# A change to a kernel

A Trainium2 kernel in raw Bass. Each change is traced through the code before it is run; then its result is given, and at the end why.

## The inputs

From the reference program:

~~~python
kernel_name = 'mk_gnn_resnorm_d4_gnn_r16_9a7dcf'
~~~

The reference program's inputs, by name, type and shape:

~~~text
x: float32 [6250, 128]
src: int32 [100000]
dst: int32 [100000]
edge_attr_128: float32 [100000, 128]
edge_weight: float32 [100000]
L0_gnn_W1: float32 [128, 64]
L0_gnn_b1: float32 [64]
L0_gnn_W2: float32 [64, 128]
L0_gnn_b2: float32 [128]
L1_gnn_W: float32 [128, 128]
L1_gnn_b: float32 [128]
L2_gnn_enc_W: float32 [128, 128]
L2_gnn_enc_b: float32 [128]
L2_gnn_W1: float32 [5, 128, 256]
L2_gnn_b1: float32 [5, 256]
L2_gnn_bn1_g: float32 [5, 256]
L2_gnn_bn1_b: float32 [5, 256]
L2_gnn_W2: float32 [5, 256, 128]
L2_gnn_b2: float32 [5, 128]
L2_gnn_bn_g: float32 [5, 128]
L2_gnn_bn_b: float32 [5, 128]
L3_gnn_Wq1: float32 [128, 128]
L3_gnn_bq1: float32 [128]
L3_gnn_Wk1: float32 [128, 128]
L3_gnn_bk1: float32 [128]
L3_gnn_Wv1: float32 [128, 128]
L3_gnn_bv1: float32 [128]
L3_gnn_We1: float32 [1, 128]
L3_gnn_Ws1: float32 [128, 128]
L3_gnn_bs1: float32 [128]
L3_gnn_Wq2: float32 [128, 128]
L3_gnn_bq2: float32 [128]
L3_gnn_Wk2: float32 [128, 128]
L3_gnn_bk2: float32 [128]
L3_gnn_Wv2: float32 [128, 128]
L3_gnn_bv2: float32 [128]
L3_gnn_We2: float32 [1, 128]
L3_gnn_Ws2: float32 [128, 128]
L3_gnn_bs2: float32 [128]
~~~

## The kernel

This version passes the check below. Parts that the changes do not touch are left out, as marked.

~~~python
import concourse.bass as bass
import concourse.mybir as mybir
from contextlib import ExitStack
F32 = mybir.dt.float32
I32 = mybir.dt.int32
BF16 = mybir.dt.bfloat16
I16 = mybir.dt.int16
U8 = mybir.dt.uint8
ALU = mybir.AluOpType
ACT = mybir.ActivationFunctionType
AX = mybir.AxisListType
P = 128
N, E, D, HID = 6250, 100000, 128, 64
LAYERS, HEADS, HEAD = 5, 4, 32
EDGE_TILES = -(-E // P)
NODE_TILES = -(-N // P)
WINDOWS = NODE_TILES + 1
COLS = WINDOWS * P
GROUP = 4
RING = 4
PAIRS = -(-(EDGE_TILES + NODE_TILES - 1) // (GROUP * RING)) * GROUP * RING
GROUPS = PAIRS // GROUP
ROUNDS = GROUPS // RING
KBLOCKS = -(-(PAIRS + 2 * GROUP) // P)
KCOLS = KBLOCKS * P
CHUNK = 400
# ... lines 27 to 32 stand in the diff
MARCH = LOT + NODE_TILES - 1
LEGS = 8
LEG = MARCH // LEGS
HELD = 4
BUNCH = 3
DRAWS = 6
DEEP = 4
LOOSE = -(-(EDGE_TILES - SHEAVES * LOT + NODE_TILES - 1) // BUNCH)
LBLOCKS = -(-LOOSE * BUNCH // P)
LCOLS = LBLOCKS * P
PLACES = (0, 1, 3, 4, 5, 7)
PER = len(PLACES)
BODY = 2 * PER
LEAD = LOOSE - SHEAVES * PER
QUEUE = SHEAVES * LOT
QBLOCKS = QUEUE // P
assert CANDIDATES - (N - 1) // SPAN >= SHEAVES and SHEAVES % 2 == 0 and QUEUE % P == 0
assert LEAD >= DRAWS - 1 and BODY % DRAWS == 0 and BODY % DEEP == 0 and LCOLS >= (LOOSE + 2) * BUNCH
assert MARCH == LEGS * LEG and LEGS == 8 and LOT == 2 * LEG and HELD == 4
assert (DRAWS + 2 * DEEP) * BUNCH <= 3 * RING * GROUP
BLOCK_STEP = 3 * HID * 2
TILE_STEP = P * 4
UNIT = 8
SHELVES = 4
FILL = 4
AHEAD = 24
BESIDE = 4
TURN = 5
assert 2 * LEAD == (NODE_TILES + 1) // TURN
STEPS = WINDOWS // TURN
SLOTS = 4
assert STEPS % SLOTS == 2
SEQ_ROWS = 32
SPANS = (40, 48, 56, 64)
STARTS = (0, 40, 88, 144)
FRESH = 8
assert sum(SPANS) == GROUPS and all(b == a + FRESH for a, b in zip(SPANS, SPANS[1:]))
FAR = -1.0e30
EPS = 1e-5
CREDIT = 64
PAD_NODE = WINDOWS * P
class Gate:
    def __init__(self, ctx, nc, name, credit=CREDIT):
        self.sem = ctx.enter_context(nc.semaphore(name))
        self.base = credit
        self.credit = credit
    def at(self, n):
        return self.base + n
    def passed(self, n):
        self.base += n
class Ctx:
    pass
def _setup(ctx, nc):
    c = Ctx()
    c.nc = nc
    def sb(name, shape, dt=F32):
        return ctx.enter_context(nc.sbuf_tensor(name, shape, dt))
    c.A = sb("bigA", [P, COLS])
    c.Bwide = sb("bigB", [P, WINDOWS * (D + 2 * HEADS)])
    c.B = c.Bwide[:, 0:COLS]
    c.C = sb("bigC", [P, COLS])
    c.def_at = -(-nc.sbuf_base // 32) * 32
    c.DEF = sb("bigDEF", [P, 3 * COLS])
    c.DE = c.DEF[:, 0:2 * COLS]
    c.F = c.DEF[:, 2 * COLS:3 * COLS]
    c.D = c.DE[:, 0:COLS]
    c.E = c.DE[:, COLS:2 * COLS]
    rings = sb("rings", [P, 3 * RING * GROUP * P])
    c.rings = rings[:, :]
    c.gbuf, c.ebuf, c.sel = (
        rings[:, i * RING * GROUP * P:(i + 1) * RING * GROUP * P].rearrange("p (a b x) -> p a b x", a=RING, b=GROUP)
        for i in range(3))
    c.normal = rings[:, 0:SLOTS * TURN * P]
    c.idx = sb("idx", [P, RING, GROUP], I32)
    c.pick = sb("pick", [P, DRAWS, BUNCH], I32)
    c.pairs = sb("pairs", [P, 3 * KCOLS])
    c.srcK = c.pairs[:, 0:KCOLS].bitcast(I32)
    c.relK = c.pairs[:, KCOLS:2 * KCOLS]
    c.wK = c.pairs[:, 2 * KCOLS:3 * KCOLS]
    rows = sb("rows", [P, 2 * KCOLS], I32)
    c.tRow = rows[0:1, 0:KCOLS]
    c.nRow = rows[0:1, KCOLS:2 * KCOLS]
    c.srcL = c.pairs[:, 0:LCOLS].bitcast(I32)
    c.relL = c.pairs[:, LCOLS:2 * LCOLS]
    c.march = c.pairs[:, 2 * LCOLS:2 * LCOLS + SHEAVES * MARCH].bitcast(I32)
    c.tLoose = rows[0:1, 0:LCOLS]
    c.nLoose = rows[0:1, LCOLS:2 * LCOLS]
    c.bases = rows[:, 2 * LCOLS:2 * LCOLS + SHEAVES]
    c.relS = rows[:, 2 * LCOLS + 32:2 * LCOLS + 32 + QUEUE].bitcast(F32)
    assert 2 * LCOLS + SHEAVES * MARCH <= 3 * KCOLS and 2 * LCOLS + 32 + QUEUE <= 2 * KCOLS
    c.ident = sb("ident", [P, P])
    c.ones = sb("ones", [P, P])
    c.bias = sb("bias", [P, 3 * D + HEADS])
    c.wide_iota = sb("iota", [P, SPAN])
    c.iota = c.wide_iota[:, 0:P]
    c.small = sb("small", [P, 64])
    c.eps = sb("eps", [P, 1])
    c.node = sb("node", [P, NODE_TILES])
    c.stats = sb("stats", [P, 2, (FULL + 1) * 6])
    c.W1g = sb("W1g", [P, HID])
    c.W2g = sb("W2g", [HID, D])
    c.W1T = sb("W1T", [P, D])
    c.encW = sb("encW", [P, D])
    c.W1 = sb("W1", [P, 2 * D])
    c.W2 = sb("W2", [P, 2, D])
    c.W3 = sb("W3", [P, 4 * D + HEADS])
    c.parts = (0, D + HEADS, 2 * D + HEADS, 3 * D + HEADS)
# ... lines 140 to 146 stand in the diff
        c.gates[name] = g
        return g
    c.index = gate("index")
    c.select = gate("select")
    c.joined = gate("joined")
    c.message = gate("message")
    c.product = gate("product")
    c.added = gate("added")
    c.turned = gate("turned")
    c.scored = gate("scored")
    c.centred = gate("centred")
    c.squared = gate("squared")
    c.varied = gate("varied")
    c.rooted = gate("rooted")
    c.chunked = gate("chunked")
    c.meaned = gate("meaned")
    c.small_dve = gate("small_dve")
    c.small_pe = gate("small_pe")
    c.small_pool = gate("small_pool")
    c.tick_pe = gate("tick_pe")
    c.tick_act = gate("tick_act")
    c.tick_dve = gate("tick_dve")
    c.tick_pool = gate("tick_pool")
    c.tick_sp = gate("tick_sp")
    c.staged = gate("staged")
    c.cleared = gate("cleared")
    c.applied = gate("applied")
    c.keyed = gate("keyed")
    c.expanded = gate("expanded")
    c.fed = gate("fed")
    c.counted = gate("counted")
    c.told = gate("told")
    c.high = gate("high")
    c.rest = gate("rest")
    c.middle = gate("middle")
    c.low = gate("low")
    c.near = gate("near")
    c.hot = gate("hot")
    c.spent = gate("spent")
    c.summed = gate("summed")
    c.drawn = gate("drawn")
    c.close = gate("close")
    c.marked = gate("marked")
    c.blended = gate("blended")
    c.scattered = gate("scattered")
    c.lined = gate("lined")
    c.drained = gate("drained")
    c.cleaned = gate("cleaned")
    c.struck = gate("struck")
    c.lumped = gate("lumped")
    c.hotload = [gate(f"hotload{i}", 0) for i in range(HELD)]
    c.steps = [gate(f"steps{i}", 0) for i in range(2)]
    c.fetched = [gate(f"fetched{i}", 0) for i in range(SHELVES)]
    c.stowed = [gate(f"stowed{i}", 0) for i in range(SHELVES)]
    c.drawing = [gate(f"drawing{i}", 0) for i in range(DRAWS)]
    c.sheaf = [gate(f"sheaf{i}", 0) for i in range(2)]
    c.row = [gate(f"row{i}", 0) for i in range(4)]
    c.gathered = [gate(f"gathered{i}", 0) for i in range(RING)]
    c.attrs = [gate(f"attrs{i}", 0) for i in range(RING)]
    c.loaded = gate("loaded", 0)
    c.stored = [gate(f"stored{i}", 0) for i in range(SLOTS)]
    c.spilled = [gate(f"spilled{i}", 0) for i in range(RING)]
    c.moved = gate("moved", 0)
    c.whole = gate("whole")
    c.names = [0]
    def name(what):
        c.names[0] += 1
        return f"{what}_{c.names[0]}"
    c.name = name
    return c
def _hold(eng, gate, n, tick=None):
    v = gate.at(n)
    eng.wait_ge(gate.sem, v)
    if tick is not None and not isinstance(v, int):
# ... lines 221 to 226 stand in the diff
    eng.wait_ge(gate.sem, gate.at(0))
def _start(c, ins):
    nc = c.nc
    c.raw = c.B[:, 1024:1024 + EDGE_TILES].bitcast(I32)
    loads = [
        (c.A[:, :], ins["xT"]),
        (c.W1g[:, :], ins["L0_gnn_W1"]), (c.W2g[:, :], ins["L0_gnn_W2"]), (c.W1T[:, :], ins["L1_W_T"]),
        (c.encW[:, :], ins["L2_gnn_enc_W"]),
        (c.cols[:, 0:ins["cols"].shape[1]], ins["cols"]),
    ]
    for i in (0, 1):
        loads.append((c.We[:, i, :], ins[f"L3_gnn_We{i + 1}"].to_broadcast([P, D])))
    with nc.Block() as block:
        @block.sync
        def _(e):
            e.dma_start(c.raw, ins["dst"].rearrange("t p -> (t p)").rearrange("(a b) -> a b", a=P)
                        ).then_inc(c.loaded.sem, 16)
            c.loaded.passed(16)
            gates = c.stored + c.spilled
            assert len(gates) == len(loads)
            for (dst, src), g in zip(loads, gates):
                e.dma_start(dst, src).then_inc(g.sem, 16)
                g.passed(16)
            e.wait_ge(c.loaded.sem, c.loaded.at(0))
        @block.vector
        def _(e):
            for g in c.gates.values():
                if g.credit:
                    e.sem_inc(g.sem, g.credit)
            e.memset(c.ones[:, :], 1.0)
            e.memset(c.eps[:, :], EPS)
    with nc.Block() as block:
        @block.gpsimd
        def _(e):
            _small(c, e, c.small_pool, 1, lambda: e.iota(
                c.idx[:, :, :].rearrange("p a b -> p (a b)"), [[1, RING * GROUP]], base=0, channel_multiplier=0))
            _small(c, e, c.small_pool, 1, lambda: e.memset(c.ident[:, :], 0.0))
            _small(c, e, c.small_pool, 1, lambda: e.affine_select(
                out=c.ident[:, :], in_=c.ident[:, :], compare_op=ALU.not_equal, fill=1.0, base=0,
                pattern=[[-1, P]], channel_multiplier=1))
            _small(c, e, c.small_pool, 1, lambda: e.iota(c.wide_iota[:, :], [[1, SPAN]], base=0, channel_multiplier=0,
                                                          allow_small_or_imprecise_dtypes=True))
            _small(c, e, c.small_pool, 1, lambda: e.iota(c.node[:, :], [[P, NODE_TILES]], base=0, channel_multiplier=1,
                                                          allow_small_or_imprecise_dtypes=True))
def _walk(c, ins, dram):
    nc = c.nc
    s = c.small
    start, edge_lo, edge_hi, full, steps, ends, shift, number = (
        c.B[:, 64 * i:64 * i + WINDOWS] for i in range(8))
    span = EDGE_TILES // 2
    flat = c.B[:, 2048:2048 + span].bitcast(I16)
    hits = [c.B[:, 3072 + k * 400:3072 + k * 400 + span].bitcast(BF16) for k in range(4)]
    mark = c.B[:, 2560:2560 + WINDOWS].bitcast(BF16)
    began, across = c.B[0:WINDOWS, 2624:2625], c.B[0:WINDOWS, 2632:2632 + WINDOWS]
    whole = c.B[:, 512:512 + 2 * 64].bitcast(I32)
    pair = c.B[:, 704:704 + KBLOCKS]
    node = c.B[:, 720:720 + KBLOCKS]
    edge = c.B[:, 736:736 + KBLOCKS]
    node_i = c.B[:, 752:752 + KBLOCKS].bitcast(I32)
    edge_i = c.B[:, 768:768 + KBLOCKS].bitcast(I32)
    far = c.B[:, 784:784 + KBLOCKS]
    grid = c.C[:, 6000:6000 + KBLOCKS * NODE_TILES].rearrange("p (k n) -> p k n", n=NODE_TILES)
    grid2 = c.C[:, 512:512 + KBLOCKS * NODE_TILES].rearrange("p (k n) -> p k n", n=NODE_TILES)
    c.ends, c.shift, c.number, c.pair, c.edge_i = ends, shift, number, pair, edge_i
    c.grid = grid
    n = NODE_TILES
    with nc.psum_tensor("walk_ps", [P, WINDOWS], F32) as ps, nc.psum_tensor("hits_ps", [P, span], F32) as hits_ps:
        with nc.Block() as block:
            @block.gpsimd
            def _(e):
                e.iota(number, [[1, WINDOWS]], base=0, channel_multiplier=0, allow_small_or_imprecise_dtypes=True)
                e.iota(pair, [[P, KBLOCKS]], base=0, channel_multiplier=1, allow_small_or_imprecise_dtypes=True)
            @block.vector
            def _(e):
                _small(c, e, c.small_dve, 1, lambda: e.memset(mark, 0.0))
                e.memset(mark[:, WINDOWS - 1:WINDOWS], 1.0)
                _small(c, e, c.small_dve, 1, lambda: e.tensor_copy(flat, c.raw))
                for w in range(WINDOWS):
                    e.wait_ge(c.spent.sem, c.spent.at(w - 3))
                    e.tensor_scalar(hits[w % 4], flat, float(P * w), None, ALU.is_lt).then_inc(c.hot.sem, 1)
# ... lines 307 to 460 left out
def _lots(c, ins, dram, attr, sorted_attr):
# ... lines 462 to 466 left out
    begin, span, good, before, base, mine = (B[:, 1280 + 64 * i:1280 + 64 * i + n] for i in range(6))
    begin, span, good, before, base = (t[:, 0:CANDIDATES] for t in (begin, span, good, before, base))
# ... lines 469 to 537 left out
    with counting, nc.psum_tensor(c.name("ends"), [P, 512], F32) as ps, nc.psum_tensor(c.name("count"), [P, 512], F32) as count_ps, \
# ... lines 539 to 687 left out
    with nc.psum_tensor(c.name("rel"), [P, 4, 512], F32) as ps:
        with nc.Block() as block_:
# ... lines 690 to 710 left out
            def _(e):
                e.wait_ge(c.told.sem, c.told.at(1))
                for b, (t, at, count) in enumerate(((wide_d, 0, LBLOCKS), (wide_s, 0, LBLOCKS),
                                                    (wide_d, LBLOCKS, QBLOCKS), (wide_s, LBLOCKS, QBLOCKS))):
                    for k in range(count):
# ... lines 716 to 928 left out
def _shelves(t, at, size, count):
    return [t[:, at + k * size * D:at + (k + 1) * size * D].rearrange("p (a x) -> p a x", x=D) for k in range(count)]
# ... lines 931 to 936 left out
        at, landing = first + k * size + a, c.fetched[b]
# ... lines 938 to 943 left out
def _stow(c, e, first, count, shelves, turns=()):
    for k in range(count):
        b, use = k % len(shelves), k // len(shelves)
        size = shelves[b].shape[1]
        at = first + k * size
# ... lines 949 to 954 left out
    for b in range(min(len(shelves), count)):
        e.wait_ge(c.stowed[b].sem, c.stowed[b].at(16 * len(range(b, count, len(shelves)))))
def _stowed(c, count, shelves, turns=()):
    for b, shelf in enumerate(shelves):
        uses = len(range(b, count, len(shelves)))
# ... lines 960 to 965 left out
class Fill:
    def __init__(self, c, count, shelves):
        self.c, self.count, self.shelves = c, count, shelves
        self.first = c.filled
        c.filled += count * FILL
    def fetch(self, e):
        for k in range(self.count):
            _fetch(self.c, e, self.first, k, self.shelves)
    def stow(self, e):
        _stow(self.c, e, self.first, self.count, self.shelves)
    def done(self):
        _stowed(self.c, self.count, self.shelves)
def _bunch(nc, eng, row, q, top, why, groups=1):
    return nc.values_load_multi_w_load_instructions(
        row[0:1, bass.ds(q * BUNCH, groups * BUNCH)], engines=[eng.engine], min_val=0, max_val=top,
        skip_runtime_bounds_check_because=why)[1]
def _words_one(nc, eng, row, k):
    return nc.values_load_multi_w_load_instructions(
        row[0:1, bass.ds(k, 1)], engines=[eng.engine], min_val=0, max_val=COLS - SPAN,
        skip_runtime_bounds_check_because="clamped when it was made")[1][0]
def _words(nc, eng, row, q, top, why, groups=1):
    return nc.values_load_multi_w_load_instructions(
        row[0:1, bass.ds(q * GROUP, groups * GROUP)], engines=[eng.engine], min_val=0, max_val=top,
        skip_runtime_bounds_check_because=why)[1]
def _nodes(nc, c, eng, q, groups=1):
    return _words(nc, eng, c.nRow, q, WINDOWS - 1, "it counts node tiles", groups)
def _converse(c, table, query, agg, odd, score, spill, dram, x, skip, offset, spare, weights=()):
# ... lines 993 to 1013 left out
    fall, same, factor = flat[:, 808:812], flat[:, 812:816], flat[:, 816:816 + HEADS + 1]
# ... lines 1015 to 1024 left out
        return t.rearrange("p (c j h) -> p j h c", h=HEADS, c=SEQ_ROWS)
    def flags(k):
        return c.F[:, PAIRS * HEADS:PAIRS * HEADS + seq(k) + 2]
    def fresh(k):
        at = PAIRS * HEADS + most + 4
        return c.F[:, at:at + seq(k) + 1]
    def run(k):
        at = PAIRS * HEADS + 2 * most + 5
        return room[:, 0:most] if k == last else c.F[:, at:at + seq(k)]
    def alpha(k):
        return room[:, most:2 * most] if k == last else spare[:, 2048:2048 + seq(k)]
    def told(k):
        return c.F[:, PAIRS * HEADS:PAIRS * HEADS + most] if k == last else spare[:, 1088:1088 + seq(k)]
    def step(k, n):
        return 43 * k + 15 * max(0, k - 1) + n
    def rounds(k):
        return STARTS[k] // RING, (STARTS[k] + SPANS[k]) // RING
    def per_head(row):
        return row.rearrange("a (h x) -> a h x", h=HEADS)
    with nc.psum_tensor(c.name("part"), [P, 2, GROUP, 2 * P], F32) as part, \
            nc.psum_tensor(c.name("turned"), [P, 2, GROUP, P], F32) as turned, \
            nc.psum_tensor(c.name("halves"), [P, 2, 2, 2 * P], F32) as halves, nc.Block() as block:
        soft = halves[:, :, :, :].rearrange("p a b x -> p (a b x)")
        skips = part[:, :, :, :].rearrange("p a b x -> p (a b x)").rearrange("p (k x) -> p k x", k=4)
        @block.sync
        def _(e):
            def store(i, g):
                e.wait_ge(c.gathered[g].sem, c.gathered[g].at(16 * GROUP * (i + 1)))
                e.dma_start(spill[bass.ds(i * RING + g, 1), :, :, :].rearrange("a p r f -> (a p) r f"),
                            gbuf[:, g, :, D:2 * D]).then_inc(c.spilled[g].sem, 16)
            def load(i, g):
                q = i * RING + g
                e.wait_ge(c.blended.sem, c.blended.at(q - 1))
                e.dma_start(value[:, g % 2, :, :], spill[bass.ds(q, 1), :, :, :].rearrange("a p r f -> (a p) r f")
                            ).then_inc(c.attrs[g].sem, 16)
            def bounds(k):
                src = dram.seq[STARTS[k] * GROUP * P:STARTS[k] * GROUP * P + SEQ_ROWS * seq(k)].rearrange(
                    "(c x) -> c x", x=seq(k))
                wide = bass.AP(src.tensor, src.offset, [[seq(k), SEQ_ROWS], [1, seq(k) + 2]])
                for h in range(HEADS):
                    e.dma_start(flags(k)[h * SEQ_ROWS:(h + 1) * SEQ_ROWS, :], wide).then_inc(c.moved.sem, 16)
            _load(c, e, weights)
            bounds(0)
            with _loop(e, *rounds(0)) as i:
                for g in range(RING):
                    store(i, g)
            for k in range(1, last + 1):
                begin, end = rounds(k)
                for n in range(FRESH):
                    store(begin + n // RING, n % RING)
                e.wait_ge(c.lined.sem, c.lined.at(step(k - 1, 8)))
                bounds(k)
                for g in range(RING):
                    e.wait_ge(c.spilled[g].sem, c.spilled[g].at(16 * begin))
                with _loop(e, begin + FRESH // RING, end) as i:
                    for g in range(RING):
                        load(i - SPANS[k] // RING, g)
                        store(i, g)
            for g in range(RING):
                e.wait_ge(c.spilled[g].sem, c.spilled[g].at(16 * ROUNDS))
            e.wait_ge(c.blended.sem, c.blended.at(STARTS[last]))
            e.wait_ge(c.product.sem, c.product.at(GROUPS))
            for g in range(RING):
                e.dma_start(c.gbuf[:, g, :, :], spill[STARTS[last] + g, :, :, :]).then_inc(c.attrs[g].sem, 16)
            if weights:
                e.wait_ge(c.loaded.sem, c.loaded.at(0))
        @block.gpsimd
        def _(e):
            def index(i, g):
                q = i * RING + g
                _hold(e, c.joined, q - RING + 1, c.tick_pool)
                _hold(e, c.spilled[g], 16 * i, c.tick_pool)
                e.tensor_copy(c.idx[:, g, :], c.srcK[:, bass.ds(q * GROUP, GROUP)]).then_inc(c.index.sem, 1)
            index(0, 0)
            with _loop(e, 0, ROUNDS) as i:
                for g in range(RING):
                    _hold(e, c.index, i * RING + g + 1, c.tick_pool)
                    for r in range(GROUP):
                        e.indirect_dma_start(gbuf[:, g, r, :], None, table,
                                             bass.IndirectOffsetOnAxis(ap=c.idx[:, g, r:r + 1], axis=0)
# ... lines 1105 to 1112 stand in the diff
        def _(e):
            def select(q, g):
                e.wait_ge(c.product.sem, c.product.at(q - RING + 1))
                for r in range(GROUP):
                    e.activation(c.sel[:, g, r, :], c.iota[:, :], ACT.Abs,
                                 bias=c.relK[:, bass.ds(q * GROUP + r, 1)], scale=-1.0).then_inc(c.near.sem, 1)
                e.wait_ge(c.near.sem, c.near.at((q + 1) * GROUP))
                e.activation(c.sel[:, g, :, :], c.sel[:, g, :, :], ACT.Relu, bias=c.ones[:, 0:1], scale=-1.0
                             ).then_inc(c.select.sem, 1)
            def look(i, g):
                q = i * RING + g
                _hold(e, c.product, q - 1, c.tick_act)
                e.wait_ge(c.turned.sem, c.turned.at(q + 1))
                e.activation(turn[:, g % 2, :, :], turned[:, g % 2, :, :], ACT.Copy).then_inc(c.message.sem, 1)
                select(q + 2, (g + 2) % RING)
            def draw(q, g):
                e.wait_ge(c.scattered.sem, c.scattered.at(2 * (q - RING + 1)))
                for r in range(GROUP):
                    e.activation(marks[:, g, r, :], c.iota[:, :], ACT.Abs,
                                 bias=c.relK[:, bass.ds(q * GROUP + r, 1)], scale=-1.0).then_inc(c.close.sem, 1)
                e.wait_ge(c.close.sem, c.close.at((q + 2) * (GROUP // 2)))
                e.activation(marks[:, g, :, :], marks[:, g, :, :], ACT.Relu, bias=c.ones[:, 0:1], scale=-1.0
                             ).then_inc(c.drawn.sem, 1)
            def extend(k, q, g):
                e.wait_ge(c.scattered.sem, c.scattered.at(2 * (q - 1)))
                e.copy(msg[:, g % 2, :, D:D + HEADS], lot(score, q)).then_inc(c.expanded.sem, 1)
                e.copy(msg[:, g % 2, :, D + HEADS:cell], lot(told(k), q - STARTS[k])).then_inc(c.expanded.sem, 1)
            def soft_part(k, n):
                if n == 0:
                    e.wait_ge(c.lined.sem, c.lined.at(step(k, 5)))
                    e.copy(alpha(k), soft[:, 0:seq(k)]).then_inc(c.lined.sem, 1)
                if n == 5:
                    e.wait_ge(c.lined.sem, c.lined.at(step(k, 33)))
                    e.activation(alpha(k), alpha(k), ACT.Exp, scale=HEAD ** -0.5).then_inc(c.lined.sem, 1)
                    e.wait_ge(c.lined.sem, c.lined.at(step(k, 35)))
                    for h in range(HEADS):
                        e.copy(by_row(scores(k), k)[:, :, h, :],
                               soft[:, 0:seq(k)].rearrange("p (j h c) -> p j h c", h=HEADS, c=SEQ_ROWS)[:, :, h, :]
                               ).then_inc(c.lined.sem, 1)
                if n == 7 and k > 0:
                    e.wait_ge(c.lined.sem, c.lined.at(step(k, 49)))
                    e.activation(factor[:, 0:HEADS], fall, ACT.Exp, scale=HEAD ** -0.5).then_inc(c.lined.sem, 1)
            def skipped(chunks):
                for n in chunks:
                    e.wait_ge(c.applied.sem, c.applied.at(n + 1))
                    e.activation(skip[:, n * CHUNK:(n + 1) * CHUNK], skips[:, n % 4, 0:CHUNK], ACT.Identity,
                                 bias=offset).then_inc(c.chunked.sem, 1)
            select(0, 0)
            select(1, 1)
            with _loop(e, *rounds(0)) as i:
                for g in range(RING):
                    look(i, g)
            for k in range(1, last + 1):
                begin, end = rounds(k)
                for n in range(FRESH):
                    look(begin + n // RING, n % RING)
                    soft_part(k - 1, n)
                if k == 1:
                    draw(0, 0)
                def steps(i, final):
                    for g in range(RING):
                        q = i * RING + (g - SPANS[k])
                        look(i, g)
                        if not (final and g == RING - 1):
                            extend(k - 1, q + 1, (g + 1) % RING)
                        if g % 2 == 0:
                            draw(q + 2, (g + 2) % RING)
                e.wait_ge(c.lined.sem, c.lined.at(step(k, 0)))
                extend(k - 1, STARTS[k - 1], 0)
                with _loop(e, begin + FRESH // RING, end - 1) as i:
                    steps(i, False)
                steps(end - 1, True)
            soft_part(last, 0)
            skipped(range(CHUNKS // 2))
            skipped(range(CHUNKS // 2, CHUNKS))
            soft_part(last, 5)
            soft_part(last, 7)
        @block.tensor
        def _(e):
            def turned_to(i, g):
# ... lines 1193 to 1602 left out
def _room(c, spare, width):
# ... lines 1604 to 1609 left out
    r.cells = c.DEF[:, COLS:COLS + NODE_TILES * cell].bitcast(U8)
# ... lines 1611 to 1621 left out
    tile, at = BUNCH * P, DRAWS * BUNCH * P
# ... lines 1623 to 1627 left out
def _mixed(c, kind, table, agg, width, dram, room, begin=None, attr=None, weights=(), fresh=False, fill=None):
# ... lines 1629 to 1637 left out
    def q_of(i, n):
        return i * BODY + (LEAD + n)
    def real(i, n):
        return not isinstance(i, int) or q_of(i, n) < LOOSE
    def uses(i, n, ring):
        return (i * (BODY // ring) + ((LEAD + n) // ring + 1)) * (16 * BUNCH)
    def draw(n):
        return (LEAD + n) % DRAWS
    def deep(n):
        return (LEAD + n) % DEEP
# ... lines 1648 to 1672 left out
    def piece(t):
        count = min(TURN, NODE_TILES - t * TURN)
        return room.table[:, t * TURN * 3 * width:(t * TURN + count) * 3 * width].rearrange(
            "p (a j f) -> p a j f", j=3, f=width)
    def staged(t):
        count = min(TURN, NODE_TILES - t * TURN)
        return room.stage[t % shelves][:, 0:count * width].rearrange("p (t f) -> p t f", f=width)
    with ExitStack() as ctx:
# ... lines 1681 to 1684 left out
        bank_bytes = wide[:, :].bitcast(U8)
# ... lines 1686 to 1688 left out
        def _(e):
            def load_row(t):
                e.wait_ge(c.low.sem, c.low.at(t + 1 - shelves))
                count = min(TURN, NODE_TILES - t * TURN)
                e.dma_start(staged(t), rows[t:t + 1, :, 0:count, :].rearrange("a p t f -> (a p) t f")
# ... lines 1694 to 1699 left out
                    e.dma_start(ebuf[:, deep(n), r, :], attr[0][bass.ds(tile[r], 1), :, :].rearrange(
                        "a p f -> (a p) f")).then_inc(c.attrs[deep(n)].sem, 16)
            def load_sheaf(i, h):
                _hold(e, c.struck, lots(i, h, 0) - batches, c.tick_sp)
                e.dma_start(room.msg[h], attr[1][bass.ds(i * 2 + h, 1), :, :, :].rearrange("a p t f -> (a p) t f")
                            ).then_inc(c.sheaf[h].sem, 16)
            def load_hots(i, h, k):
                _hold(e, c.spent, legs(i, h, k) + (1 - HELD), c.tick_sp)
                e.dma_start(room.hots[:, k % HELD, :],
                            dram.hots[bass.ds(i * 2 + h, 1), k, :, :].rearrange("a p x -> (a p) x")
                            ).then_inc(c.hotload[k % HELD].sem, 16)
            def load_near(i, h, k):
                _hold(e, c.hot, (legs(i, h, k) - 1) * 2, c.tick_sp)
                e.dma_start(room.near[k % 2], dram.steps.rearrange("(q a) x -> q (a x)", a=LEG)[
                    bass.ds(legs(i, h, k), 1), :].to_broadcast([P, LEG * P])).then_inc(c.steps[k % 2].sem, 16)
            def keep_hots(i, h, k):
                _hold(e, c.hot, (legs(i, h, k) + 1) * 2, c.tick_sp)
                e.dma_start(dram.hots[bass.ds(i * 2 + h, 1), k, :, :].rearrange("a p x -> (a p) x"),
                            room.hots[:, k % HELD, :]).then_inc(c.hotload[k % HELD].sem, 16)
            def supply(i, h, k):
                if not fresh:
                    load_hots(i, h, k)
                    return
                if exists(*leg_after(i, h, k)[0:2]):
                    load_near(*leg_after(i, h, k))
                keep_hots(i, h, k)
            def half(i, h):
                for m in range(PER):
                    n = h * PER + m
                    if edge and real(i, n + DEEP):
                        load_attr(i, n + DEEP)
                    if edge and m == 2 and not initial(i, h):
                        load_sheaf(i, h)
                    for leg in legs_of(i, h, m):
                        supply(*leg)
            _load(c, e, weights)
            if edge:
                for n in range(2):
                    load_attr(0, n - LEAD)
            for t in range(shelves):
                load_row(t)
            if edge:
                for n in range(2, DEEP):
                    load_attr(0, n - LEAD)
                load_sheaf(0, 0)
            if fresh:
                load_near(0, 0, 0)
            for n in range(-LEAD, 0):
                for t in (2 * (n + LEAD), 2 * (n + LEAD) + 1):
                    if t + shelves < STEPS:
                        load_row(t + shelves)
                if edge:
                    load_attr(0, n + DEEP)
                if n >= -3:
                    supply(0, 0, n + 3)
            for h in range(2):
                half(0, h)
            with _loop(e, 1, final) as i:
                for h in range(2):
                    half(i, h)
            for h in range(2):
                half(final, h)
            if fresh:
                for g in c.hotload:
                    e.wait_ge(g.sem, g.at(16 * SHEAVES * LEGS // HELD))
            if fill:
                fill.stow(e)
            if weights:
                e.wait_ge(c.loaded.sem, c.loaded.at(0))
        @block.gpsimd
        def _(e):
            def index(i, n):
                _hold(e, c.product, q_of(i, n) - DRAWS + 1, c.tick_pool)
                e.tensor_copy(c.pick[:, draw(n), :], c.srcL[:, bass.ds(q_of(i, n) * BUNCH, BUNCH)]
                              ).then_inc(c.index.sem, 1)
            def fetch(i, n):
                _hold(e, c.index, q_of(i, n) + 1, c.tick_pool)
                for r in range(BUNCH):
                    e.indirect_dma_start(gbuf[:, draw(n), r, 0:width], None, table,
                                         bass.IndirectOffsetOnAxis(ap=c.pick[:, draw(n), r:r + 1], axis=0)
# ... lines 1780 to 1785 stand in the diff
            with _loop(e, 0, rounds) as i:
                for n in range(BODY):
                    fetch(i, n)
            if fill:
                fill.fetch(e)
        @block.scalar
        def _(e):
            def select(i, n):
                q = q_of(i, n)
                to = sel[:, deep(n), :, :]
                _hold(e, c.product, q - DEEP + 1, c.tick_act)
                for r in range(BUNCH):
                    e.activation(to[:, r, :], c.iota[:, :], ACT.Abs, bias=c.relL[:, bass.ds(q * BUNCH + r, 1)],
                                 scale=-1.0).then_inc(c.near.sem, 1)
                e.wait_ge(c.near.sem, c.near.at(q * BUNCH + BUNCH))
                e.activation(to, to, ACT.Relu, bias=c.ones[:, 0:1], scale=-1.0).then_inc(c.select.sem, 1)
            def relu(i, n):
                x = gbuf[:, draw(n), :, :]
                e.wait_ge(c.joined.sem, c.joined.at(q_of(i, n) + 1))
                e.activation(x, x, ACT.Relu).then_inc(c.message.sem, 1)
            def clean(i, h, b):
                x = room.msg[h][:, b * batch:(b + 1) * batch, :]
                _hold(e, c.drained, lots(i, h, b) + 1, c.tick_act)
                e.activation(x, x, ACT.Relu).then_inc(c.cleaned.sem, 1)
            def high(t):
                e.wait_ge(c.row[t % shelves].sem, c.row[t % shelves].at(16 * (t // shelves + 1)))
                e.copy(piece(t)[:, :, 0, :], staged(t)).then_inc(c.high.sem, 1)
            def middle(t):
                _hold(e, c.rest, t + 1, c.tick_act)
                e.copy(piece(t)[:, :, 1, :], staged(t)).then_inc(c.middle.sem, 1)
            def ahead(i, n):
                if real(i, n + DEEP - 1):
                    select(i, n + DEEP - 1)
            def half(i, h):
                for m in range(PER):
                    n = h * PER + m
                    if edge:
                        relu(i, n)
                    ahead(i, n)
                    if edge and m < 3 and exists(*earlier(i, h)):
                        for b in ((0, 1), (2,), (3,))[m]:
                            clean(*earlier(i, h), b)
            for n in range(-LEAD, DEEP - 1 - LEAD):
                select(0, n)
            for n in range(-LEAD, 0):
                for t in (2 * (n + LEAD), 2 * (n + LEAD) + 1):
                    high(t)
                    if t > 0:
                        middle(t - 1)
                if n == -1:
                    middle(STEPS - 1)
                if edge:
                    relu(0, n)
                ahead(0, n)
            for h in range(2):
                half(0, h)
            with _loop(e, 1, final) as i:
                for h in range(2):
                    half(i, h)
            for h in range(2):
                half(final, h)
            if edge:
                for b in range(batches):
                    clean(final, 1, b)
        @block.tensor
        def _(e):
            def scatter(i, n):
                q = q_of(i, n)
                _hold(e, c.select, q + 1, c.tick_pe)
                _hold(e, c.added, (q - 1) * BUNCH, c.tick_pe)
                if edge:
                    _hold(e, c.message, q + 1, c.tick_pe)
                else:
                    _hold(e, c.drawing[draw(n)], uses(i, n, DRAWS), c.tick_pe)
                for r in range(BUNCH):
                    last = e.matmul(part[0:width, (LEAD + n) % 2, r, :], gbuf[:, draw(n), r, 0:width],
                                    sel[:, deep(n), r, :], start=True, stop=True)
                last.then_inc(c.product.sem, 1)
            def place(hop, j):
                return (hop * 2 if width == D else hop) + 2 * width * j
# ... lines 1866 to 1926 left out
            for n in range(-LEAD, 0):
# ... lines 1928 to 1940 left out
        def _(e):
# ... lines 1942 to 1986 left out
            def adds(i, n, where):
                q = q_of(i, n)
                _hold(e, c.product, q + 1, c.tick_dve)
                for r in range(BUNCH):
                    into = wins[0:width, bass.ds(where[r], 1), :].rearrange("p a x -> p (a x)")
                    e.wait_ge(c.added.sem, c.added.at(q * BUNCH + r))
                    e.tensor_tensor(into, into, part[0:width, (LEAD + n) % 2, r, :], ALU.add).then_inc(c.added.sem, 1)
            def places(i, n, count):
                return _bunch(nc, e, c.nLoose, q_of(i, n), WINDOWS - 1, "it counts node tiles", count)
# ... lines 1996 to 2018 left out
            if edge:
                for n in range(2):
                    join(0, n - LEAD)
            for n in range(-LEAD, 0):
                for t in (2 * (n + LEAD), 2 * (n + LEAD) + 1):
# ... lines 2024 to 2206 left out
def _chain(c, eng, mine, steps):
    for n, (who, make) in enumerate(steps):
        if who == mine:
            make(eng).then_inc(c.whole.sem, 1)
        eng.wait_ge(c.whole.sem, c.whole.at(n + 1))
# ... lines 2212 to 2227 left out
def _project(c, x, both, query, we, weights=()):
# ... lines 2229 to 2386 left out
        at = n % SLOTS * size + t * P
# ... lines 2388 to 2577 left out
def build(nc, ins, out):
    with ExitStack() as ctx:
# ... lines 2580 to 2587 left out
        both = nc.dram_tensor("rows_key_value", [COLS, 2 * D], F32, kind="Internal").ap()
# ... lines 2589 to 2606 left out
        def fill(count, t, at, shelves):
            return Fill(c, count, _shelves(t, at, FILL, shelves))
# ... lines 2609 to 2691 left out
    columns, at = [], {}
# ... lines 2693 to 2697 left out
        at[name] = (sum(b.shape[1] for b in columns), width)
# ... lines 2699 to 2708 left out
~~~

## The check

Each version is built for the chip and then run in the instruction-level simulator with its race detector on. The run must end, and the outputs must be finite and agree with the reference within bounds. A version can fail by a data race, a semaphore race, a deadlock, NaN or inf, wrong values, a read of memory that it has not written, or a refusal by the build. The simulator fills memory that was never written with NaN and refuses most reads of bytes that still belong to an earlier tile.

## Change 1, to the kernel above

~~~diff
--- before.py
+++ after.py
@@ -27,6 +27,7 @@
 CHUNKS = COLS // CHUNK
 FULL = N // CHUNK
 LOT = 16
+REST, SHORT = 448, 224
 SHEAVES = 24
 CANDIDATES = E // (LOT * P)
 SPAN = 256
@@ -140,7 +141,7 @@
     c.product_we = sb("product_we", [P, D])
     c.We = sb("We", [P, 2, D])
     c.cols = sb("cols", [P, 64])
-    c.idle = sb("idle", [32, GROUP, P])
+    c.idle = sb("idle", [32, GROUP + 1, 448], U8)
     c.gates = {}
     def gate(name, credit=CREDIT):
         g = Gate(ctx, nc, name, credit)
@@ -221,6 +222,8 @@
         eng.sem_inc(tick.sem, 1)
 def _loop(eng, first, end):
     return eng.bass.Fori(first, end, engines=[eng.engine], hint_back_edge=True, head_slot={eng.engine: 0})
+def _rest(c, eng, region, count):
+    eng.memset(c.idle[:, region, 0:count], 0)
 def _small(c, eng, gate, count, make):
     make().then_inc(gate.sem, 1)
     gate.passed(1)
@@ -1105,8 +1108,8 @@
                                              ).then_inc(c.gathered[g].sem, 16)
                         if r == 2:
                             index(i + (g + 1) // RING, (g + 1) % RING)
-                        else:
-                            e.memset(c.idle[:, r if r < 2 else 2 + g % 2, :], 0.0)
+                        if r != 2:
+                            _rest(c, e, r if r < 2 else 2 + g % 2, REST)
             e.wait_ge(c.product.sem, c.product.at(GROUPS))
             e.memset(odd, 0.0)
         @block.scalar
@@ -1780,6 +1783,10 @@
                                          ).then_inc(c.drawing[draw(n)].sem, 16)
                     if r == 1:
                         index(i, n + 1)
+                    if r == 0:
+                        _rest(c, e, 0, REST)
+                    else:
+                        _rest(c, e, 2 * r - 1 + (LEAD + n) % 2, SHORT if r == 1 else REST)
             index(0, -LEAD)
             for n in range(-LEAD, 0):
                 fetch(0, n)
~~~

### Trace

1. Hunks, in order.
 - Hunk 1 adds module constants `REST, SHORT = 448, 224`.
 - Hunk 2 changes `c.idle` from `[32, GROUP, P]` F32 (4 x 128 x 4 = 2048 B per partition) to `[32, GROUP + 1, 448]` U8 (5 x 448 = 2240 B).
 - Hunk 3 adds `_rest`, a memset of `c.idle[:, region, 0:count]` to 0 with no semaphore.
 - Hunk 4 (`_converse`, gpsimd) replaces the F32 memset by `_rest` on regions 0, 1, 2 + g % 2, with count 448.
 - Hunk 5 (`_mixed`, gpsimd `fetch`) adds three memsets per fetch: region 0 at r = 0, region 1 or 2 at r = 1 (count 224), region 3 or 4 at r = 2 (count 448).

2. Space. The total is close enough to the limit to add up, with each tensor rounded to 32 B, as `c.def_at = -(-nc.sbuf_base // 32) * 32` suggests. NODE_TILES = 49, WINDOWS = 50, COLS = 6400, EDGE_TILES = 782, PAIRS = 832, KBLOCKS = 7, KCOLS = 896.
 - bigA 25600, bigB 50 x 136 x 4 = 27200, bigC 25600, bigDEF 76800: 155200.
 - rings 24576: 179776. idx 64, pick 96: 179936.
 - pairs 10752, rows 7168: 197856.
 - ident 512, ones 512, bias 1568, iota 1024, small 256, eps 32, node 224: 201984.
 - stats 2 x 16 x 6 x 4 = 768: 202752.
 - W1g 256, W2g 512, W1T 512, encW 512, W1 1024, W2 1024, W3 2080: 208672.
 - product_we 512, We 1024, cols 256: 210464.
 - idle 2240: 212704.
 The Trainium skill's SBUF page gives about 208 KiB usable after the descriptor scratch, which is about 212,800 B. That leaves about 100 B, against about 300 B before. A few hidden 32-byte constants would still fit. Five regions of 512 B would have reached 213024 and overflowed. The printed allocations fit; any that the left-out lines might hold cannot be counted.

3. Legality of the memset. The engine is gpsimd, the target is SBUF, and the dtype is U8, for which the skill's start rule allows any address. The region offsets are 0, 448, 896, 1344 and 1792 B. The largest region index in `_converse` is 2 + 1 = 3. In `_mixed` it is 2 * 2 - 1 + 1 = 4, with five regions present. The counts 448 and 224 stay within the row of 448. The value 0 is exact. `_rest` is at module level and both callers pass `c`, `e`, an integer region and a count. `g`, `r` and `n` are Python integers even inside `_loop`; only `i` is a register, and no region depends on it. Nothing is out of bounds.

4. `_converse`, ordering of writes to the same region. Per group: `_hold(e, c.index, i * RING + g + 1, ...)`, DMA 0, rest region 0, DMA 1, rest region 1, DMA 2, index copy of q + 1, DMA 3, rest region 2 + g % 2. Could region 0 at q + 1 race with region 0 at q? The hold at q + 1 waits for index count q + 2. That is the increment of the copy issued after both early rests of q. The rests sit on partitions 0-31, and the skill says that each Q7 core takes up instruction N+1 after finishing its own share of N. The copy completes only when all cores are done, so its increment follows those shares. Regions 0 and 1 are ordered.

5. Region 2 + g % 2 in `_converse`. At q = 0 (g = 0) region 2 is written after the copy for q = 1. The hold at q = 1 does not cover it, but q = 1 writes region 3. The hold at q = 2 needs the copy issued in q = 1, later than region 2's write at q = 0; region 2 is then rewritten. At the trip change, g = 3 uses region 3 and g = 0 uses region 2, so the alternation holds since RING = 4 is even. The change of row width does not alter it, since the regions stay disjoint.

6. `_mixed`, parameters. `2 * LEAD == (NODE_TILES + 1) // TURN` gives 10, so LEAD = 5. PER = 6, BODY = 12. LOOSE = ceil((782 - 384 + 48) / 3) = 149 = 5 + 144, in agreement with LEAD. The fetch sequence is LEAD + n = 0..4 before the loop, then 5..16 in each trip.

7. `_mixed`, region 0. In fetch k it is written before `index(i, n + 1)`, which comes at r = 1. Fetch k + 1 begins with `_hold(e, c.index, q_of(i, n) + 1, c.tick_pool)`, which needs exactly that copy. The rewrite follows the wait. Closed.

8. `_mixed`, r = 1. Here the new memset stands after the `if r == 1: index(i, n + 1)` block, so it follows the copy. Would one fixed region be unordered? It would, but the region is 1 + (LEAD + n) % 2. Fetch 0 writes region 1 after copy 1. Fetch 1 waits for copy 1 and writes region 2 after issuing copy 2. Fetch 2 waits for copy 2, which is queued after fetch 0's region 1 write, and then rewrites region 1. The wait covers it.

9. `_mixed`, r = 2. Region 3 + (LEAD + n) % 2: fetch 0 writes 3, fetch 1 writes 4, fetch 2 writes 3 after its wait for copy 2. The argument is the same. At the entry to the loop, n = -1 has parity 4 % 2 = 0 and n = 0 has 5 % 2 = 1. At a back edge, n = 11 has 16 % 2 = 0 and n = 0 has 1. Last trip: the same residues, since BODY is even. No two neighbouring fetches share a region above 0.

10. Between functions. Both start with an index copy (`index(0, 0)` or `index(0, -LEAD)`) and then hold for it before any rest. Every rest of an earlier block was queued before that copy. A leftover write to region 3, or one whose byte range straddles regions in another phase, is therefore complete. All callers use the same 448-byte pitch in any case.

11. Effects on neighbours. The new memsets increment nothing, so the counts of `c.index` and `c.drawing` stay as they were. They touch neither `c.pick` nor `gbuf`. Pool's `index` copy still waits on `c.product` for q - DRAWS + 1, and the memsets add delay without adding a wait, so there is no new cycle. The memsets read nothing, and no printed line reads `c.idle`, so neither its unwritten bytes nor its contents can reach an output. The gathers in `_mixed`'s `fetch` take their offsets from `c.pick`, whose copy was already waited for.

12. Weighing. The riskiest new access is the r = 1 memset placed after the index copy. It is closed by the alternation `2 * r - 1 + (LEAD + n) % 2` together with the index hold two fetches later. The second risk is the small space left, about 100 B, which the printed sum still grants. No race, count change or illegal operand was found, so the forecast is that the version passes.

Verdict before the run: it passes the check (chance of passing: 90 in 100).

### Result

The version passed the check.

## Why change 1 passed

A near version failed with a data race:

~~~text
RaceCondition: Serialization hazard (Pool instruction with Q7 core 2 writing SBUF partitions 32-47 then Pool instruction with Q7 core 0 writing SBUF partitions 32-47): the earlier instruction is Pool instruction #289 and engine Pool is only synchronized with Pool instructions through #285 when the current instruction issues; two Q7 cores both reading, or both writing, the same 16 SBUF partitions at the same time can corrupt data and hang the Pool engine (seen on trn2 hardware). Make the Pool engine wait for the earlier instruction's completion before it issues the current one.
Earlier instruction:
[cut]
~~~

From that version to this one:

~~~diff
--- before.py
+++ after.py
@@ -142,5 +142,5 @@
     c.We = sb("We", [P, 2, D])
     c.cols = sb("cols", [P, 64])
-    c.idle = sb("idle", [P, 2, 4 * P], BF16)
+    c.idle = sb("idle", [32, GROUP + 1, 448], U8)
     c.gates = {}
     def gate(name, credit=CREDIT):
@@ -224,5 +224,5 @@
     return eng.bass.Fori(first, end, engines=[eng.engine], hint_back_edge=True, head_slot={eng.engine: 0})
 def _rest(c, eng, region, count):
-    eng.memset(c.idle[32 * (region // 2):32 * (region // 2 + 1), region % 2, 0:count], 0.0)
+    eng.memset(c.idle[:, region, 0:count], 0)
 def _small(c, eng, gate, count, make):
     make().then_inc(gate.sem, 1)
@@ -1109,8 +1109,6 @@
                         if r == 2:
                             index(i + (g + 1) // RING, (g + 1) % RING)
-                        if r < 2:
-                            _rest(c, e, r, REST)
-                        else:
-                            _rest(c, e, 2 * (r - 1) + g % 2, SHORT if r == 2 else REST)
+                        if r != 2:
+                            _rest(c, e, r if r < 2 else 2 + g % 2, REST)
             e.wait_ge(c.product.sem, c.product.at(GROUPS))
             e.memset(odd, 0.0)
@@ -1789,5 +1787,5 @@
                         _rest(c, e, 0, REST)
                     else:
-                        _rest(c, e, 2 * r + (LEAD + n) % 2, SHORT if r == 1 else REST)
+                        _rest(c, e, 2 * r - 1 + (LEAD + n) % 2, SHORT if r == 1 else REST)
             index(0, -LEAD)
             for n in range(-LEAD, 0):
~~~

The easiest place to break is a `_rest` queued straight behind a full-width index copy. In `_mixed` at r = 1, `index(i, n + 1)` issues the `c.pick` copy over 128 partitions, and the next Pool instruction is `_rest(c, e, 2 * r - 1 + (LEAD + n) % 2, ...)`, with no wait between them.

Q7 cores count from the operand's start partition (a settled fact). The copy starts at 0, so core 2 writes partitions 32-47. The line that keeps this right is `eng.memset(c.idle[:, region, 0:count], 0)` on the `[32, GROUP + 1, 448]` tensor. Every rest starts at 0, so cores 0 and 1 serve partitions 0-15 and 16-31 in both instructions.

The near version wrote `c.idle[32 * (region // 2):32 * (region // 2 + 1), ...]`. Regions 2 and 3 start at partition 32, where core 0 writes 32-47. That is the message's "Q7 core 2 ... then ... Q7 core 0". A rest spans 32 partitions and uses no core 2, so the earlier instruction is likely an index copy. The rest behind it is either the `_converse` one at r = 2 or the `_mixed` one at r = 1; the message is cut before naming the pair.

The deciding rule comes from the message. The skill's GPSIMD page adds that consecutive Pool instructions are no barrier between cores.

On a chip. No chip run of this version is shown, and a pass in the simulator leaves that open.

The trace in hindsight. The recounted space sum gives 212704 B and about 100 B left, and LOOSE = 149 and LEAD = 5 also hold.

Steps 4 to 9 order rewrites of the same idle bytes through the index hold. Step 4 notes partitions 0-31 and each core's own share, which is close to the deciding fact. No step asks whether the copy and the rest queued behind it put the same core on the same partitions. Step 12 therefore credits the region alternation and leaves the start partition unnamed.

The result settles step 2's doubt about allocations in left-out lines: the tensors fit. It also shows that the checker accepts the U8 memsets of step 3.

To carry over. When unsynchronized Pool memsets are added or moved beside wider Pool instructions, work out from each operand's start partition which Q7 core serves each 16 partitions. Disjoint bytes do not help if two cores both read, or both write, there with no wait or explicit drain between them.
